# A change to a kernel

A Trainium2 kernel in Tile for eight cores. Each change is traced through the code before it is run; then its result is given, and at the end why.

## The inputs

From the reference program:

~~~python
kernel_name = 'mk_decoder_preln_d1_seqx_r8_e9bd60'
~~~

The reference program's inputs, by name, type and shape, before any split over the cores:

~~~text
x: bfloat16 [16, 56, 512]
ctx_4096: bfloat16 [16, 1500, 512]
L0_attn_wq: bfloat16 [512, 512]
L0_attn_wk: bfloat16 [512, 128]
L0_attn_wv: bfloat16 [512, 128]
L0_attn_wo: bfloat16 [512, 512]
L0_xattn_Wq_d: bfloat16 [512, 64]
L0_xattn_W_qk: bfloat16 [64, 512]
L0_xattn_Wkv_d: bfloat16 [512, 32]
L0_xattn_Wv_u: bfloat16 [32, 512]
L0_ffn_gate: bfloat16 [8, 16]
L0_ffn_kernel: bfloat16 [512, 512]
L0_ffn_bias: bfloat16 [512]
L0_ffn_lora_A: bfloat16 [16, 32, 512]
L0_ffn_lora_B: bfloat16 [16, 512, 32]
L0_ffn_lora_A_shared: bfloat16 [32, 512]
L0_ffn_lora_B_shared: bfloat16 [512, 32]
~~~

## The kernel

This version passes the check below. Lines that stand in the diff are not repeated here, as marked.

~~~python
import concourse.bass as bass
import concourse.tile as tile
from concourse import mybir
from concourse.masks import make_identity
BF = mybir.dt.bfloat16
F32 = mybir.dt.float32
AF = mybir.ActivationFunctionType
OP = mybir.AluOpType
AX = mybir.AxisListType
CORES = ("core_a", "core_b", "hbm")
S = 56
D = 512
NK = 1500
NP = 125
NT = 12
EPS = 1e-5
def input_shard_spec():
    return {
        "x": (CORES, None, None),
        "ctx_4096": (CORES, None, None),
        "L0_ffn_gate": (CORES, None),
    }
def bc(ap, n):
    return ap.unsqueeze(1).to_broadcast([ap.shape[0], n, *ap.shape[1:]])
def kernel(tc, ins, outs):
    nc = tc.nc
    x, ctx = ins["x"], ins["ctx_4096"]
    out = outs[0]
    wq, wk, wv, wo = (ins["L0_attn_w" + c] for c in "qkvo")
    wqd, wqk = ins["L0_xattn_Wq_d"], ins["L0_xattn_W_qk"]
    wkvd, wvu = ins["L0_xattn_Wkv_d"], ins["L0_xattn_Wv_u"]
    gate, kern, bias = ins["L0_ffn_gate"], ins["L0_ffn_kernel"], ins["L0_ffn_bias"]
    la, lb = ins["L0_ffn_lora_A"], ins["L0_ffn_lora_B"]
    las, lbs = ins["L0_ffn_lora_A_shared"], ins["L0_ffn_lora_B_shared"]
    with (
        tc.sbuf_pool(name="w", bufs=1) as W,
        tc.sbuf_pool(name="a", bufs=1) as A,
        tc.sbuf_pool(name="r", bufs=3) as R,
        tc.psum_pool(name="ps", bufs=2) as P,
# ... lines 40 to 97 stand in the diff
            nc.gpsimd.affine_select(
                out=mneg[64 * b : 64 * b + 64],
                in_=mneg[64 * b : 64 * b + 64],
                compare_op=OP.is_ge,
                fill=-1e30,
                base=0,
# ... lines 104 to 153 stand in the diff
                    qkv[:, 0, rep * 128 : rep * 128 + 128],
                    wq_r[:, rep, k],
                    xnT[:, k],
# ... lines 157 to 189 stand in the diff
                            sp[64 * b : 64 * b + S, a2, e * 224 : e * 224 + 224],
                            kT[32 * a : 32 * a + 32, e, 64 * b : 64 * b + S],
                            qT[32 * a : 32 * a + 32, :, 64 * b : 64 * b + S],
                            start=False,
                            stop=True,
                            tile_position=(32 * a, 64 * b),
                            skip_group_check=True,
                        )
            nc.scalar.activation(
                pS[:, 4 * half : 4 * half + 4].rearrange("p (a e) r i -> p a (e r i)", e=2),
                sp[:, :, 0:448],
# ... lines 201 to 272 stand in the diff
                qx_p[:, m], wqk2[:, m].rearrange("k t j l -> k (t j l)"), cqT[:], start=True, stop=True
            )
# ... lines 275 to 287 stand in the diff
                        tp[:, t, k, 0:NP],
# ... lines 289 to 299 stand in the diff
                    nc.tensor.matmul(cn[:, t], cT[:, t, k], wkvd_s[:, k], start=k == 0, stop=k == 3)
            nc.vector.tensor_copy(
                ckv[b][:, 2 * p : 2 * p + 2],
                cn[:].unsqueeze(2).to_broadcast([128, 2, 2, 32]),
            )
            ct = P.tile([128, 128], BF, tag="tp")
            nc.tensor.transpose(
# ... lines 307 to 455 stand in the diff
~~~

## The check

Each version is built for the chip and then run in the instruction-level simulator with its race detector on. The run must end, and the outputs must be finite and agree with the reference within bounds. A version can fail by a data race, a semaphore race, a deadlock, NaN or inf, wrong values, a read of memory that it has not written, or a refusal by the build. The simulator fills memory that was never written with NaN and refuses most reads of bytes that still belong to an earlier tile. Tile gives a tile its slot at its first write; tiles of one tag take their slots in the order in which the code first writes them, while other ready work may be reordered; a deadlock over slots is found when the kernel is built. The race detector takes semaphore waits and drains, with what follows from them, as order. Queue order serves between TensorE's matmuls and transposes, except in the row-tile case below; on another engine it does not order a compute instruction's write after an earlier compute instruction's read, whatever the distance. It also counts as data races, when nothing orders them, two engines on one PSUM bank and 32-partition quadrant, reads included; two matmuls from different row tiles of one tiling mode into one bank and quadrant; and two Pool instructions in which different Q7 cores both read or both write the same 16 partitions, the cores being counted from each operand's start partition. A wait on an engine's compute instruction covers its earlier compute instructions. Most reads of SBUF or PSUM bytes last written under another tensor's name are refused, padding included.

## Change 1, to the kernel above

~~~diff
--- before.py
+++ after.py
@@ -40,58 +40,43 @@
         tc.psum_pool(name="pq", bufs=1) as Q,
     ):
         xt = A.tile([128, D], BF, name="xt")
-        nc.sync.dma_start(xt[0:S], x[0])
+        nc.vector.memset(xt[96:128], 0.0)
+        xf = x.flatten_outer() if hasattr(x, "flatten_outer") else x.rearrange("b i d -> (b i) d")
+        nc.sync.dma_start(xt[0:64], xf[0:64])
         nc.scalar.dma_start(xt[64 : 64 + S], x[1])
-        nc.gpsimd.dma_start(xt[S:64], x[0, 0:8])
-        nc.gpsimd.dma_start(xt[64 + S : 128], x[0, 0:8])
         wq_s = W.tile([128, 4, D], BF, name="wq_s")
         wk_s = W.tile([128, 4, 128], BF, name="wk_s")
         wv_s = W.tile([128, 4, 128], BF, name="wv_s")
         wo_s = W.tile([128, 4, D], BF, name="wo_s")
+        nc.sync.dma_start(wk_s[:], wk.rearrange("(p k) n -> p k n", k=4))
         nc.sync.dma_start(wq_s[:], wq.rearrange("(p k) n -> p k n", k=4))
-        nc.sync.dma_start(wk_s[:], wk.rearrange("(p k) n -> p k n", k=4))
-        nc.sync.dma_start(wv_s[:], wv.rearrange("(p k) n -> p k n", k=4))
+        nc.scalar.dma_start(wv_s[:], wv.rearrange("(p k) n -> p k n", k=4))
+        nc.scalar.preload_act_table_set("natural_log_exp_and_others")
         wkvd_s = W.tile([128, 4, 32], BF, name="wkvd_s")
-        nc.gpsimd.dma_start(wkvd_s[:], wkvd.rearrange("(k p) n -> p k n", k=4))
+        nc.sync.dma_start(wkvd_s[:], wkvd.rearrange("(k p) n -> p k n", k=4))
         cx = [A.tile([128, NT, D], BF, name=f"cx{b}") for b in range(2)]
         def load_ctx(eng, b, t0, t1):
             eng.dma_start(
                 cx[b][:NP, t0:t1], ctx[b].rearrange("(p t) d -> p t d", t=NT)[:, t0:t1]
             )
         load_ctx(nc.sync, 0, 0, 4)
-        nc.sync.dma_start(wo_s[:], wo.rearrange("(p k) n -> p k n", k=4))
-        wqd_s = W.tile([128, 4, 64], BF, name="wqd_s")
-        nc.gpsimd.dma_start(wqd_s[:], wqd.rearrange("(k p) n -> p k n", k=4))
-        wqk_s = W.tile([64, D], BF, name="wqk_s")
-        nc.gpsimd.dma_start(wqk_s[:], wqk[:, :])
         load_ctx(nc.sync, 0, 4, 8)
+        nc.sync.dma_start(wo_s[:], wo.rearrange("(k p) n -> p k n", k=4))
         load_ctx(nc.sync, 0, 8, 12)
         load_ctx(nc.sync, 1, 0, 6)
         load_ctx(nc.sync, 1, 6, 12)
         kern_s = W.tile([128, 4, D], BF, name="kern_s")
-        nc.sync.dma_start(kern_s[:], kern.rearrange("(k p) n -> p k n", k=4))
         la_s = W.tile([128, 4, D], BF, name="la_s")
         nc.sync.dma_start(la_s[:], la.rearrange("(k n) r i -> (n r) k i", k=4))
         lb_s = W.tile([128, 64, 32], BF, name="lb_s")
         nc.sync.dma_start(lb_s[:], lb.rearrange("n (a b) r -> (n a) b r", a=8))
-        aa = W.tile([64, D], BF, name="aa")
-        nc.gpsimd.dma_start(aa[32:64], las[:, :])
-        bs_s = W.tile([128, 4, 32], BF, name="bs_s")
-        nc.gpsimd.dma_start(bs_s[:], lbs.rearrange("(k p) r -> p k r", k=4))
-        wvu_s = W.tile([128, D], BF, name="wvu_s")
-        for c in range(4):
-            nc.gpsimd.dma_start(wvu_s[32 * c : 32 * c + 32], wvu[:, :])
-        bias_s = W.tile([128, D], BF, name="bias_s")
-        nc.gpsimd.dma_start(bias_s[:], bias[:].unsqueeze(0).to_broadcast([128, D]))
-        g4 = W.tile([4, 4], BF, name="g4")
-        nc.gpsimd.dma_start(g4[:], gate[:, :].rearrange("o (k n) -> (o n) k", n=4))
-        g16 = W.tile([16, 1], BF, name="g16")
-        nc.gpsimd.dma_start(g16[:], gate[:, :].rearrange("o n -> n o"))
-        nc.scalar.preload_act_table_set("natural_log_exp_and_others")
+        nc.sync.dma_start(kern_s[:], kern.rearrange("(k p) n -> p k n", k=4))
         ident = W.tile([128, 128], BF, name="ident")
         make_identity(nc, ident[:])
         eps_t = W.tile([128, 1], F32, name="eps_t")
         nc.vector.memset(eps_t[:], EPS)
+        warm = W.tile([128, D], BF, name="warm")
+        nc.vector.memset(warm[:], 0.0)
         mneg = W.tile([128, S], BF, name="mneg")
         nc.gpsimd.memset(mneg[:], 0.0)
         for b in range(2):
@@ -104,50 +89,75 @@
                 pattern=[[1, S]],
                 channel_multiplier=-1,
             )
+        va = A.tile([128, 8, 17], BF, name="va")
+        nc.gpsimd.memset(va[:], 1.0)
+        zer = W.tile([128, 16, 17], BF, name="zer")
+        nc.gpsimd.memset(zer[:], 0.0)
         par = W.tile([128, 2], F32, name="par")
-        nc.gpsimd.memset(par[:], 0.0)
         par4 = W.tile([128, 4, 2, 16], BF, name="par4")
         nc.vector.tensor_copy(
             par4[:], ident[:].rearrange("p (a e d) -> p a e d", a=4, e=2)
         )
         nc.vector.tensor_reduce(par[:, 0:1], par4[:, :, 0, :], AX.XY, OP.add)
         nc.vector.tensor_reduce(par[:, 1:2], par4[:, :, 1, :], AX.XY, OP.add)
-        identf = W.tile([128, 128], F32, name="identf")
-        nc.vector.tensor_copy(identf[:], ident[:])
-        ones_f = W.tile([128, 64], F32, name="ones_f")
-        nc.vector.memset(ones_f[:], 1.0)
         ones32 = W.tile([128, 32], BF, name="ones32")
-        nc.vector.memset(ones32[:], 1.0)
-        zer = W.tile([128, 272], BF, name="zer")
-        nc.gpsimd.memset(zer[:], 0.0)
+        nc.gpsimd.memset(ones32[:], 1.0)
         cmean = W.tile([128, 128], BF, name="cmean")
         nc.gpsimd.memset(cmean[:], 1.0 / D)
+        cTs = [A.tile([128, 2, 4, 128], BF, name=f"cT{i}") for i in range(3)]
+        for cT in cTs:
+            nc.gpsimd.memset(cT[:, :, :, NP:128], 0.0)
+        wqd_s = W.tile([128, 4, 64], BF, name="wqd_s")
+        nc.gpsimd.dma_start(wqd_s[:], wqd.rearrange("(k p) n -> p k n", k=4))
+        wqk_s = W.tile([64, D], BF, name="wqk_s")
+        nc.gpsimd.dma_start(wqk_s[:], wqk[:, :])
+        g4 = W.tile([4, 4], BF, name="g4")
+        nc.gpsimd.dma_start(g4[:], gate[:, :].rearrange("o (k n) -> (o n) k", n=4))
+        g16 = W.tile([16, 1], BF, name="g16")
+        nc.gpsimd.dma_start(g16[:], gate[:, :].rearrange("o n -> n o"))
+        las_s = W.tile([32, D], BF, name="las_s")
+        nc.gpsimd.dma_start(las_s[:], las[:, :])
+        bs_s = W.tile([128, 4, 32], BF, name="bs_s")
+        nc.gpsimd.dma_start(bs_s[:], lbs.rearrange("(k p) r -> p k r", k=4))
+        wvu_s = W.tile([128, D], BF, name="wvu_s")
+        for c in range(4):
+            nc.gpsimd.dma_start(wvu_s[32 * c : 32 * c + 32], wvu[:, :])
+        bias_s = W.tile([128, D], BF, name="bias_s")
+        nc.gpsimd.dma_start(bias_s[:], bias[:].unsqueeze(0).to_broadcast([128, D]))
+        wm = Q.tile([128, D], F32, tag="tx")
+        for _ in range(9):
+            nc.tensor.matmul(wm[:], warm[:, 0:128], warm[:], start=True, stop=True)
         def stats(src, tag):
+            n = src.shape[0]
             st = R.tile([128, 6], F32, tag="st")
-            nc.vector.bn_stats(st[:], src)
+            nc.vector.bn_stats(st[:n], src)
             mv = R.tile([128, 2], F32, tag="mv")
-            nc.vector.bn_aggr(mv[:], st[:])
+            nc.vector.bn_aggr(mv[:n], st[:n])
             lnv = R.tile([128, 1], F32, tag="lnv")
-            nc.scalar.activation(lnv[:], mv[:, 1:2], AF.Ln, bias=eps_t[:])
+            nc.scalar.activation(lnv[:n], mv[:n, 1:2], AF.Ln, bias=eps_t[:n])
             rs = A.tile([128, 1], F32, name="rs" + tag)
-            nc.scalar.activation(rs[:], lnv[:], AF.Exp, scale=-0.5)
+            nc.scalar.activation(rs[:n], lnv[:n], AF.Exp, scale=-0.5)
             return mv, rs
         mv1, r1 = stats(xt[:], "1")
         xn = A.tile([128, D], BF, name="xn")
         nc.vector.tensor_scalar(xn[:], xt[:], mv1[:, 0:1], r1[:], OP.subtract, OP.mult)
-        xnT_p = Q.tile([128, 4, 128], BF, tag="po")
+        xnT_p = Q.tile([128, 4, 128], BF, tag="pp")
         xnv = xn[:].rearrange("r (p k) -> r k p", k=4)
         for k in range(4):
             nc.tensor.transpose(xnT_p[:, k], xnv[:, k], ident[:])
         xnT = A.tile([128, 4, 128], BF, name="xnT")
         nc.vector.tensor_copy(xnT[:], xnT_p[:])
         wq_r = W.tile([128, 4, 4, 128], BF, name="wq_r")
-        for rep, eng in enumerate((nc.gpsimd.tensor_copy, nc.scalar.copy, nc.scalar.copy, nc.vector.tensor_copy)):
+        for rep, eng in enumerate((nc.scalar.copy, nc.vector.tensor_copy, nc.vector.tensor_copy, nc.gpsimd.tensor_copy)):
             eng(
                 wq_r[:, rep].rearrange("p k (g d) -> p k g d", d=16),
                 wq_s[:].rearrange("p k (g r d) -> p r k g d", r=4, d=16)[:, rep],
             )
         qkv = P.tile([128, 2, 512], F32, tag="sc")
+        for k in range(4):
+            nc.tensor.matmul(qkv[:, 1, 0:128], wk_s[:, k], xnT[:, k], start=k == 0, stop=k == 3)
+        for k in range(4):
+            nc.tensor.matmul(qkv[:, 1, 128:256], xnT[:, k], wv_s[:, k], start=k == 0, stop=k == 3)
         for rep in range(4):
             for k in range(4):
                 nc.tensor.matmul(
@@ -157,33 +167,29 @@
                     start=k == 0,
                     stop=k == 3,
                 )
-        for k in range(4):
-            nc.tensor.matmul(qkv[:, 1, 0:128], wk_s[:, k], xnT[:, k], start=k == 0, stop=k == 3)
-        for k in range(4):
-            nc.tensor.matmul(qkv[:, 1, 128:256], xnT[:, k], wv_s[:, k], start=k == 0, stop=k == 3)
-        qT = A.tile([128, 4, 128], BF, name="qT")
-        nc.scalar.copy(qT[:], qkv[:, 0].rearrange("p (r i) -> p r i", r=4))
         kT = A.tile([128, 2, 128], BF, name="kT")
         for e in range(2):
             nc.vector.tensor_scalar(kT[:, e], qkv[:, 1, 0:128], par[:, e : e + 1], None, OP.mult)
-        va = A.tile([128, 8, 17], BF, name="va")
-        nc.gpsimd.memset(va[:], 1.0)
         nc.vector.tensor_copy(
             va[:, :, 0:16], qkv[:, 1, 128:256].rearrange("p (g d) -> p g d", d=16)
         )
-        oa = Q.tile([128, 16, 17], F32, tag="po")
-        ob = Q.tile([128, 16, 17], F32, tag="pd")
-        oab = [oa, ob]
-        for o in oab:
-            nc.tensor.matmul(o[:], ident[:], zer[:].rearrange("p (h d) -> p h d", d=17), start=True, stop=True)
+        qT = A.tile([128, 4, 128], BF, name="qT")
+        qp = qkv[:, 0].rearrange("p (r i) -> p r i", r=4)
+        nc.scalar.copy(qT[:, 0:2], qp[:, 0:2])
+        nc.vector.tensor_copy(qT[:, 2:4], qp[:, 2:4])
         pS = A.tile([128, 8, 4, S], BF, name="pS")
-        for half in range(2):
+        at = A.tile([128, 32, 16], BF, name="at")
+        aT = A.tile([128, 4, 128], BF, name="aT")
+        x1_p = Q.tile([128, D], F32, tag="pp")
+        nc.tensor.matmul(x1_p[:], ident[:], xt[:], start=True, stop=False)
+        def scores(half):
             sp = P.tile([128, 2, 512], F32, tag="sc")
             for a2 in range(2):
+                nc.tensor.matmul(
+                    sp[:, a2, 0:448], ident[:], bc(mneg[:], 8), start=True, stop=True
+                )
+            for a2 in range(2):
                 a = 2 * half + a2
-                nc.tensor.matmul(
-                    sp[:, a2, 0:448], ident[:], bc(mneg[:], 8), start=True, stop=True
-                )
                 for e in range(2):
                     for b in range(2):
                         nc.tensor.matmul(
@@ -201,72 +207,73 @@
                 AF.Exp,
                 scale=0.25,
             )
-        for g in range(8):
-            for rep in range(4):
-                for b in range(2):
-                    nc.tensor.matmul(
-                        oab[g // 4][64 * b : 64 * b + S, (g % 4) * 4 + rep],
-                        pS[64 * b : 64 * b + S, g, rep],
-                        va[64 * b : 64 * b + S, g],
-                        start=False,
-                        stop=True,
-                        tile_position=(64 * b, 64 * b),
-                        skip_group_check=True,
-                    )
-        den_s = A.tile([128, 32], F32, name="den_s")
-        rec = A.tile([128, 32], F32, name="rec")
-        at = A.tile([128, 32, 16], BF, name="at")
-        for h in range(2):
-            nc.vector.tensor_scalar(
-                den_s[:, 16 * h : 16 * h + 16], oab[h][:, :, 16], 1e-30, None, OP.max
-            )
-            nc.vector.reciprocal(rec[:, 16 * h : 16 * h + 16], den_s[:, 16 * h : 16 * h + 16])
+        def values(half, o):
+            nc.tensor.matmul(o, ident[:], zer[:], start=True, stop=True)
+            for g in range(4 * half, 4 * half + 4):
+                for rep in range(4):
+                    for b in range(2):
+                        nc.tensor.matmul(
+                            o[64 * b : 64 * b + S, (g % 4) * 4 + rep],
+                            pS[64 * b : 64 * b + S, g, rep],
+                            va[64 * b : 64 * b + S, g],
+                            start=False,
+                            stop=True,
+                            tile_position=(64 * b, 64 * b),
+                            skip_group_check=True,
+                        )
+            den = R.tile([128, 16], F32, tag="den")
+            nc.vector.tensor_scalar(den[:], o[:, :, 16], 1e-30, None, OP.max)
+            rec = R.tile([128, 16], F32, tag="rec")
+            nc.vector.reciprocal(rec[:], den[:])
             nc.vector.tensor_tensor(
-                at[:, 16 * h : 16 * h + 16],
-                oab[h][:, :, 0:16],
-                rec[:, 16 * h : 16 * h + 16].unsqueeze(2).to_broadcast([128, 16, 16]),
+                at[:, 16 * half : 16 * half + 16],
+                o[:, :, 0:16],
+                rec[:].unsqueeze(2).to_broadcast([128, 16, 16]),
                 OP.mult,
             )
-        aT_p = P.tile([128, 4, 128], BF, tag="tp")
-        atv = at[:].rearrange("r h d -> r (h d)").rearrange("r (p k) -> r k p", k=4)
-        for k in range(4):
-            nc.tensor.transpose(aT_p[:, k], atv[:, k], ident[:])
-        aT = A.tile([128, 4, 128], BF, name="aT")
-        nc.vector.tensor_copy(aT[:], aT_p[:])
-        x1_p = Q.tile([128, D], F32, tag="po")
-        nc.tensor.matmul(x1_p[:], ident[:], xt[:], start=True, stop=False)
-        for k in range(4):
-            nc.tensor.matmul(x1_p[:], aT[:, k], wo_s[:, k], start=False, stop=k == 3)
-        x1h = A.tile([128, D], BF, name="x1h")
-        nc.scalar.copy(x1h[:], x1_p[:])
-        mv2, r2 = stats(x1_p[:], "2")
-        x1l = A.tile([128, D], BF, name="x1l")
-        nc.vector.tensor_tensor(x1l[:], x1_p[:], x1h[:], OP.subtract)
-        x1T_p = Q.tile([128, 4, 128], BF, tag="pd")
-        for k in range(4):
-            nc.tensor.transpose(x1T_p[:, k], x1h[:, k * 128 : k * 128 + 128], ident[:])
-        x1T = A.tile([128, 4, 128], BF, name="x1T")
-        nc.scalar.copy(x1T[:], x1T_p[:])
-        wm_p = P.tile([128, 64], F32, tag="tp")
+            aT_p = Q.tile([128, 2, 128], BF, tag="tx")
+            for k in range(2):
+                nc.tensor.transpose(
+                    aT_p[:, k],
+                    at[:, 16 * half + 8 * k : 16 * half + 8 * k + 8].rearrange("r h d -> r (h d)"),
+                    ident[:],
+                )
+            nc.vector.tensor_copy(aT[:, 2 * half : 2 * half + 2], aT_p[:])
+            for k in range(2 * half, 2 * half + 2):
+                nc.tensor.matmul(x1_p[:], aT[:, k], wo_s[:, k], start=False, stop=k == 3)
+        scores(0)
+        scores(1)
+        o01 = P.tile([128, 2, 512], F32, tag="sc")
+        for half in range(2):
+            values(half, o01[:, half, 0:272].rearrange("p (h d) -> p h d", d=17))
+        wm_p = Q.tile([128, 64], F32, tag="tx")
         for k in range(4):
             nc.tensor.matmul(wm_p[:], cmean[:], wqd_s[:, k], start=k == 0, stop=k == 3)
         wqdc = W.tile([128, 4, 64], BF, name="wqdc")
         nc.vector.tensor_tensor(wqdc[:], wqd_s[:], bc(wm_p[:], 4), OP.subtract)
-        diag = A.tile([128, 128], F32, name="diag")
-        nc.vector.tensor_scalar(diag[:], identf[:], r2[:], None, OP.mult)
-        cr = P.tile([128, 2, 512], F32, tag="sc")
-        nc.tensor.matmul(cr[0:64, 1, 0:128], ones_f[:], diag[:], start=True, stop=True)
-        for k in range(4):
-            nc.tensor.matmul(cr[0:64, 0, 0:128], wqdc[:, k], x1T[:, k], start=k == 0, stop=k == 3)
-        cq0 = A.tile([64, 128], F32, name="cq0")
-        nc.scalar.copy(cq0[:], cr[0:64, 0, 0:128])
-        cqT = A.tile([64, 128], BF, name="cqT")
-        nc.vector.tensor_tensor(cqT[:], cq0[:], cr[0:64, 1, 0:128], OP.mult)
         wqk2 = W.tile([64, 8, 2, 2, 32], BF, name="wqk2")
         for t in range(2):
             nc.gpsimd.tensor_copy(
                 wqk2[:, :, t], wqk_s[:].rearrange("k (j m l) -> k m j l", j=2, m=8)
             )
+        x1h = A.tile([128, D], BF, name="x1h")
+        nc.scalar.copy(x1h[:, 0:256], x1_p[:, 0:256])
+        nc.scalar.copy(x1h[:, 256:512], x1_p[:, 256:512])
+        mv2, r2 = stats(x1_p[:], "2")
+        x1T_p = Q.tile([128, 4, 128], BF, tag="tx")
+        for k in range(4):
+            nc.tensor.transpose(x1T_p[:, k], x1h[:, k * 128 : k * 128 + 128], ident[:])
+        x1T = A.tile([128, 4, 128], BF, name="x1T")
+        nc.vector.tensor_copy(x1T[:], x1T_p[:])
+        cr = P.tile([128, 2, 512], F32, tag="sc")
+        for k in range(4):
+            nc.tensor.matmul(cr[:, 0, 0:64], x1T[:, k], wqdc[:, k], start=k == 0, stop=k == 3)
+        cqn = A.tile([128, 64], BF, name="cqn")
+        nc.vector.tensor_scalar(cqn[:], cr[:, 0, 0:64], r2[:], None, OP.mult)
+        cqT_p = Q.tile([64, 128], BF, tag="tx")
+        nc.tensor.transpose(cqT_p[:], cqn[:], ident[:])
+        cqT = A.tile([64, 128], BF, name="cqT")
+        nc.vector.tensor_copy(cqT[:], cqT_p[:])
         qx_p = P.tile([128, 8, 128], F32, tag="sc")
         for m in range(8):
             nc.tensor.matmul(
@@ -275,13 +282,13 @@
         qx = A.tile([128, 8, 128], BF, name="qx")
         nc.vector.tensor_copy(qx[:, 0:4], qx_p[:, 0:4])
         nc.scalar.copy(qx[:, 4:8], qx_p[:, 4:8])
+        x1l = A.tile([128, D], BF, name="x1l")
+        nc.vector.tensor_tensor(x1l[:], x1_p[:], x1h[:], OP.subtract)
         ckv = [A.tile([128, NT, 2, 32], BF, name=f"ckv{b}") for b in range(2)]
         ckvT = [A.tile([128, NT // 2, 128], BF, name=f"ckvT{b}") for b in range(2)]
-        cTs = [A.tile([128, 2, 4, 128], BF, name=f"cT{i}") for i in range(3)]
-        for cT in cTs:
-            nc.gpsimd.memset(cT[:, :, :, NP:128], 0.0)
         def ctx_pair(b, p):
             tp = P.tile([128, 2, 4, 128], BF, tag="tp")
+            cT = cTs[(6 * b + p) % 3]
             for t in range(2):
                 for k in range(4):
                     nc.tensor.transpose(
@@ -289,11 +296,7 @@
                         cx[b][:NP, 2 * p + t, k * 128 : k * 128 + 128],
                         ident[:NP, :NP],
                     )
-            cT = cTs[(6 * b + p) % 3]
-            if b == 0 and p % 2:
-                nc.scalar.copy(cT[:, :, :, 0:NP], tp[:, :, :, 0:NP])
-            else:
-                nc.vector.tensor_copy(cT[:, :, :, 0:NP], tp[:, :, :, 0:NP])
+            nc.vector.tensor_copy(cT[:, :, :, 0:NP], tp[:, :, :, 0:NP])
             cn = P.tile([128, 2, 32], F32, tag="tp")
             for t in range(2):
                 for k in range(4):
@@ -307,149 +310,202 @@
                 ct[:], ckv[b][:, 2 * p : 2 * p + 2].rearrange("p t j l -> p (t j l)"), ident[:]
             )
             nc.vector.tensor_copy(ckvT[b][:, p], ct[:])
-        for b in range(2):
-            for p in range(6):
-                ctx_pair(b, p)
         oT = A.tile([128, 4, 128], BF, name="oT")
-        nc.gpsimd.memset(oT[:], 0.0)
-        for b in range(2):
-            po = Q.tile([128, 4, S], F32, tag="po")
-            pd = Q.tile([128, 4, S], F32, tag="pd")
-            for t in range(NT):
-                sp = P.tile([128, 2, 512], F32, tag="sc")
-                for j in range(2):
-                    r0 = 64 * (t % 2) + 32 * j
-                    nc.tensor.matmul(
-                        sp[:NP, j, 0:448],
-                        ckvT[b][r0 : r0 + 32, t // 2, 0:NP],
-                        qx[r0 : r0 + 32, :, 64 * b : 64 * b + S],
-                        start=True,
-                        stop=True,
-                        tile_position=(r0, 0),
-                    )
-                pT = R.tile([128, 16, S], BF, tag="pT", bufs=8)
-                nc.scalar.activation(
-                    pT[:NP].rearrange("p (j m) i -> p j (m i)", j=2),
-                    sp[:NP, :, 0:448],
-                    AF.Exp,
-                    scale=float(32**-0.5),
-                )
-                pTv = pT[:NP].rearrange("p (h c) i -> p c h i", c=4)
+        pps = {}
+        pTs = {}
+        def unit_scores(b, t):
+            sp = P.tile([128, 2, 512], F32, tag="sc")
+            for j in range(2):
+                r0 = 64 * (t % 2) + 32 * j
+                nc.tensor.matmul(
+                    sp[:NP, j, 0:448],
+                    ckvT[b][r0 : r0 + 32, t // 2, 0:NP],
+                    qx[r0 : r0 + 32, :, 64 * b : 64 * b + S],
+                    start=True,
+                    stop=True,
+                    tile_position=(r0, 0),
+                )
+            pT = R.tile([128, 16, S], BF, tag="pT", bufs=10)
+            pTs[b, t] = pT
+            nc.scalar.activation(
+                pT[:NP].rearrange("p (j m) i -> p j (m i)", j=2),
+                sp[:NP, :, 0:448],
+                AF.Exp,
+                scale=float(32**-0.5),
+            )
+        def unit_values(b, t):
+            if t == 0:
+                pp_b = Q.tile([128, 2, 4, S], F32, tag="pp")
+                pps[b] = pp_b
+                nc.tensor.matmul(
+                    pps[b][:], ident[:], warm[:, 0:448].rearrange("p (a h i) -> p a h i", a=2, h=4),
+                    start=True, stop=True,
+                )
+            pT = pTs.pop((b, t))
+            pTv = pT[:NP].rearrange("p (h c) i -> p c h i", c=4)
+            for v in range(2):
                 for c in range(4):
                     nc.tensor.matmul(
-                        po[32 * c : 32 * c + 32],
-                        ckv[b][:NP, t, 0],
+                        pps[b][32 * c : 32 * c + 32, v],
+                        (ckv[b][:NP, t, 0], ones32[:NP])[v],
                         pTv[:, c],
-                        start=t == 0,
-                        stop=t == NT - 1,
+                        start=False,
+                        stop=True,
                         tile_position=(0, 32 * c),
                         skip_group_check=True,
                     )
-                for c in range(4):
-                    nc.tensor.matmul(
-                        pd[32 * c : 32 * c + 32],
-                        ones32[:NP],
-                        pTv[:, c],
-                        start=t == 0,
-                        stop=t == NT - 1,
-                        tile_position=(0, 32 * c),
-                        skip_group_check=True,
-                    )
+        F = {}
+        def ffn_gates():
+            e4 = W.tile([4, 4, 32], BF, name="e4")
+            nc.vector.tensor_copy(e4[:], ident[0:4, 0:4].unsqueeze(2).to_broadcast([4, 4, 32]))
+            e16 = W.tile([16, 16, 8], BF, name="e16")
+            nc.vector.tensor_copy(e16[:], ident[0:16, 0:16].unsqueeze(2).to_broadcast([16, 16, 8]))
+            gg_p = Q.tile([128, 5], F32, tag="tx")
+            nc.tensor.matmul(gg_p[:, 0:4], e4[:].rearrange("n m r -> n (m r)"), g4[:], start=True, stop=True)
+            nc.tensor.matmul(gg_p[:, 4:5], e16[:].rearrange("n m r -> n (m r)"), g16[:], start=True, stop=True)
+            gg = W.tile([128, 5], F32, name="gg")
+            nc.vector.tensor_copy(gg[:], gg_p[:])
+            rsel = W.tile([128, 32], BF, name="rsel")
+            nc.vector.tensor_reduce(
+                rsel[:], ident[:].rearrange("p (n r) -> p r n", n=4), AX.X, OP.max
+            )
+            gAm = W.tile([128, 4, 4, 32], BF, name="gAm")
+            for k in range(4):
+                nc.vector.tensor_scalar(gAm[:, k], bc(rsel[:], 4), gg[:, k : k + 1], None, OP.mult)
+            gBm = W.tile([128, 8], BF, name="gBm")
+            nc.vector.tensor_reduce(
+                gBm[:], ident[:].rearrange("p (n a) -> p a n", n=16), AX.X, OP.max
+            )
+            nc.vector.tensor_tensor(gBm[:], gBm[:], gg[:, 4:5].to_broadcast([128, 8]), OP.mult)
+            wvb = W.tile([128, 4, 128], BF, name="wvb")
+            nc.gpsimd.memset(wvb[:], 0.0)
+            for c in range(4):
+                nc.gpsimd.tensor_copy(
+                    wvb[32 * c : 32 * c + 32, :, 32 * c : 32 * c + 32],
+                    wvu_s[32 * c : 32 * c + 32].rearrange("l (h c d) -> l h c d", c=4, d=32)[:, :, c],
+                )
+            F.update(gAm=gAm, gBm=gBm, wvb=wvb)
+        def ffn_ab():
+            ae_p = Q.tile([128, D], F32, tag="tx")
+            for k in range(4):
+                nc.tensor.matmul(
+                    ae_p[:], F["gAm"][:, k].rearrange("p q r -> p (q r)"), la_s[:, k], start=k == 0, stop=k == 3
+                )
+            aa = W.tile([128, D], BF, name="aa")
+            nc.vector.tensor_copy(aa[:], ae_p[:])
+            be_p = P.tile([128, 16, 8], F32, tag="tp")
+            for s in range(16):
+                nc.tensor.matmul(
+                    be_p[:, s], lb_s[:, 4 * s : 4 * s + 4].rearrange("p q r -> p (q r)"), F["gBm"][:],
+                    start=True, stop=True,
+                )
+            bb = W.tile([128, 16, 8], BF, name="bb")
+            nc.vector.tensor_copy(bb[:], be_p[:])
+            bsT_p = Q.tile([32, 4, 128], BF, tag="tx")
+            for k in range(4):
+                nc.tensor.transpose(bsT_p[:, k], bs_s[:, k], ident[:])
+            bsT = W.tile([32, D], BF, name="bsT")
+            nc.vector.tensor_copy(bsT[:], bsT_p[:].rearrange("r k p -> r (k p)"))
+            F.update(aa=aa, bb=bb, bsT=bsT)
+        wf = W.tile([128, 4, D], BF, name="wf")
+        wc = W.tile([128, 4, D], BF, name="wc")
+        wvc = W.tile([128, 4, D], BF, name="wvc")
+        def ffn_we(k):
+            we_p = P.tile([128, D], F32, tag="tp")
+            nc.tensor.matmul(
+                we_p[:], las_s[:, k * 128 : k * 128 + 128], F["bsT"][:], start=True, stop=True,
+                tile_position=(0, 0),
+            )
+            wev = we_p[:].rearrange("p (a s q) -> p q s a", a=8, q=4)
+            for q in range(4):
+                nc.tensor.matmul(
+                    wev[:, q],
+                    F["aa"][32 * q : 32 * q + 32, k * 128 : k * 128 + 128],
+                    F["bb"][32 * q : 32 * q + 32],
+                    start=False,
+                    stop=True,
+                    tile_position=(32 * q, 0),
+                    skip_group_check=True,
+                )
+            nc.vector.tensor_tensor(wf[:, k], we_p[:], kern_s[:, k], OP.add)
+        def ffn_centre():
+            cm_p = Q.tile([128, D], F32, tag="tx")
+            for k in range(4):
+                nc.tensor.matmul(cm_p[:], cmean[:], wf[:, k], start=k == 0, stop=k == 3)
+            cm = W.tile([128, D], F32, name="cm")
+            nc.vector.tensor_copy(cm[:], cm_p[:])
+            for k in range(4):
+                (nc.gpsimd if k == 3 else nc.vector).tensor_tensor(wc[:, k], wf[:, k], cm[:], OP.subtract)
+            wvT_p = P.tile([128, 4, 128], BF, tag="tp")
+            for k in range(4):
+                nc.tensor.transpose(wvT_p[:, k], F["wvb"][:, k], ident[:])
+            wvT = W.tile([128, 4, 128], BF, name="wvT")
+            nc.vector.tensor_copy(wvT[:], wvT_p[:])
+            F.update(wvT=wvT)
+        def ffn_wvc(k):
+            wv_p = P.tile([128, D], F32, tag="tp")
+            nc.tensor.matmul(wv_p[:], F["wvT"][:, k], wc[:, k], start=True, stop=True)
+            nc.vector.tensor_copy(wvc[:, k], wv_p[:])
+        res = [A.tile([S, D], BF, name=f"res{b}") for b in range(2)]
+        def tail(b):
+            c0 = 64 * b
             rd = R.tile([128, 4, S], F32, tag="rd")
-            nc.vector.reciprocal(rd[:], pd[:])
-            nc.vector.tensor_tensor(oT[:, :, 64 * b : 64 * b + S], po[:], rd[:], OP.mult)
-        e4 = W.tile([4, 4, 32], BF, name="e4")
-        nc.vector.tensor_copy(e4[:], ident[0:4, 0:4].unsqueeze(2).to_broadcast([4, 4, 32]))
-        e16 = W.tile([16, 16, 8], BF, name="e16")
-        nc.vector.tensor_copy(e16[:], ident[0:16, 0:16].unsqueeze(2).to_broadcast([16, 16, 8]))
-        gg_p = P.tile([128, 5], F32, tag="tp")
-        nc.tensor.matmul(gg_p[:, 0:4], e4[:].rearrange("n m r -> n (m r)"), g4[:], start=True, stop=True)
-        nc.tensor.matmul(gg_p[:, 4:5], e16[:].rearrange("n m r -> n (m r)"), g16[:], start=True, stop=True)
-        gg = W.tile([128, 5], F32, name="gg")
-        nc.vector.tensor_copy(gg[:], gg_p[:])
-        gAm = W.tile([128, 4, 32], BF, name="gAm")
-        rsel = W.tile([128, 32], BF, name="rsel")
-        nc.vector.tensor_reduce(
-            rsel[:], ident[:].rearrange("p (n r) -> p r n", n=4), AX.X, OP.max
-        )
-        nc.vector.tensor_tensor(
-            gAm[:], bc(rsel[:], 4), gg[:, 0:4].unsqueeze(2).to_broadcast([128, 4, 32]), OP.mult
-        )
-        gBm = W.tile([128, 8], BF, name="gBm")
-        nc.vector.tensor_reduce(
-            gBm[:], ident[:].rearrange("p (n a) -> p a n", n=16), AX.X, OP.max
-        )
-        nc.vector.tensor_tensor(gBm[:], gBm[:], gg[:, 4:5].to_broadcast([128, 8]), OP.mult)
-        ae_p = P.tile([128, D], F32, tag="tp")
-        for k in range(4):
-            nc.tensor.matmul(ae_p[0:32], gAm[:, k], la_s[:, k], start=k == 0, stop=k == 3)
-        nc.vector.tensor_copy(aa[0:32], ae_p[0:32])
-        be_p = P.tile([128, 64, 8], F32, tag="tp")
-        for o in range(64):
-            nc.tensor.matmul(be_p[0:32, o], lb_s[:, o], gBm[:], start=True, stop=True)
-        bb = W.tile([64, D], BF, name="bb")
-        nc.vector.tensor_copy(
-            bb[0:32].rearrange("r (a o) -> r o a", a=8), be_p[0:32]
-        )
-        bsT_p = P.tile([128, 4, 128], BF, tag="tp")
-        for k in range(4):
-            nc.tensor.transpose(bsT_p[32:64, k], bs_s[:, k], ident[:])
-        nc.vector.tensor_copy(bb[32:64].rearrange("r (k p) -> r k p", k=4), bsT_p[32:64])
-        wf = W.tile([128, 4, D], BF, name="wf")
-        for k in range(4):
-            we_p = P.tile([128, D], F32, tag="tp")
-            nc.tensor.matmul(we_p[:], aa[:, k * 128 : k * 128 + 128], bb[:], start=True, stop=True)
-            nc.vector.tensor_tensor(wf[:, k], we_p[:], kern_s[:, k], OP.add)
-        cm_p = P.tile([128, D], F32, tag="tp")
-        for k in range(4):
-            nc.tensor.matmul(cm_p[:], cmean[:], wf[:, k], start=k == 0, stop=k == 3)
-        cm = W.tile([128, D], F32, name="cm")
-        nc.vector.tensor_copy(cm[:], cm_p[:])
-        wc = W.tile([128, 4, D], BF, name="wc")
-        for k in range(4):
-            nc.vector.tensor_tensor(wc[:, k], wf[:, k], cm[:], OP.subtract)
-        wvb = W.tile([128, 4, 128], BF, name="wvb")
-        nc.gpsimd.memset(wvb[:], 0.0)
-        for c in range(4):
-            nc.vector.tensor_copy(
-                wvb[32 * c : 32 * c + 32, :, 32 * c : 32 * c + 32],
-                wvu_s[32 * c : 32 * c + 32].rearrange("l (h c d) -> l h c d", c=4, d=32)[:, :, c],
-            )
-        wvT_p = P.tile([128, 4, 128], BF, tag="tp")
-        for k in range(4):
-            nc.tensor.transpose(wvT_p[:, k], wvb[:, k], ident[:])
-        wvT = W.tile([128, 4, 128], BF, name="wvT")
-        nc.vector.tensor_copy(wvT[:], wvT_p[:])
-        wvc = W.tile([128, 4, D], BF, name="wvc")
-        for k in range(4):
-            wv_p = P.tile([128, D], F32, tag="tp")
-            nc.tensor.matmul(wv_p[:], wvT[:, k], wc[:, k], start=True, stop=True)
-            nc.vector.tensor_copy(wvc[:, k], wv_p[:])
-        x2_p = P.tile([128, D], F32, tag="tp")
-        y_p = P.tile([128, D], F32, tag="tp")
-        nc.tensor.matmul(x2_p[:], ident[:], x1h[:], start=True, stop=False)
-        nc.tensor.matmul(x2_p[:], ident[:], x1l[:], start=False, stop=True)
-        for k in range(4):
-            nc.tensor.matmul(y_p[:], x1T[:, k], wc[:, k], start=k == 0, stop=False)
-        for k in range(4):
-            nc.tensor.matmul(
-                x2_p[:, k * 128 : k * 128 + 128], oT[:, k], wvb[:, k], start=False, stop=k == 3,
-                skip_group_check=True,
-            )
-        for k in range(4):
-            nc.tensor.matmul(y_p[:], oT[:, k], wvc[:, k], start=False, stop=k == 3)
-        mv3, r3 = stats(x2_p[:], "3")
-        xb = A.tile([128, D], F32, name="xb")
-        nc.vector.tensor_tensor(xb[:], x2_p[:], bias_s[:], OP.add)
-        res = A.tile([128, D], BF, name="res")
-        nc.vector.scalar_tensor_tensor(res[:], y_p[:], r3[:], xb[:], OP.mult, OP.add)
-        every = A.tile([128, 8, D], BF, name="every")
-        with tc.collective(replica_groups=[list(range(8))], shared_outs=[every[:]], sems=1) as cc:
-            (recv,) = cc.sems
-            n = cc.remote_dma_broadcast_einops(
-                every[:], res[:], remote_sem=recv, repeat="R p f -> S p R f"
-            )
-            cc.wait_inc(recv, n, acquire=[every[:]])
+            if b == 0:
+                nc.vector.reciprocal(rd[:], pps[b][:, 1])
+            else:
+                ld = R.tile([128, 4, S], F32, tag="ld")
+                nc.scalar.activation(ld[:], pps[b][:, 1], AF.Ln)
+                nc.scalar.activation(rd[:], ld[:], AF.Exp, scale=-1.0)
+            nc.vector.tensor_tensor(oT[:, :, c0 : c0 + S], pps[b][:, 0], rd[:], OP.mult)
+            x2_p = P.tile([S, D], F32, tag="tp")
+            y_p = P.tile([S, D], F32, tag="tp")
+            nc.tensor.matmul(x2_p[:], ident[:, c0 : c0 + S], x1h[:], start=True, stop=False)
+            nc.tensor.matmul(x2_p[:], ident[:, c0 : c0 + S], x1l[:], start=False, stop=True)
+            for k in range(4):
+                nc.tensor.matmul(y_p[:], x1T[:, k, c0 : c0 + S], wc[:, k], start=k == 0, stop=False)
+            for k in range(4):
+                nc.tensor.matmul(
+                    x2_p[:, k * 128 : k * 128 + 128], oT[:, k, c0 : c0 + S], F["wvb"][:, k],
+                    start=False, stop=True, skip_group_check=True,
+                )
+            for k in range(4):
+                nc.tensor.matmul(y_p[:], oT[:, k, c0 : c0 + S], wvc[:, k], start=False, stop=k == 3)
+            mv3, r3 = stats(x2_p[:], f"3{b}")
+            xb = R.tile([S, D], F32, tag="xb")
+            nc.vector.tensor_tensor(xb[:], x2_p[:], bias_s[:S], OP.add)
+            nc.vector.scalar_tensor_tensor(res[b][:], y_p[:], r3[:S], xb[:], OP.mult, OP.add)
+        every = [A.tile([S, 8, D], BF, name=f"every{b}") for b in range(2)]
         ov = out.rearrange("(r b) i d -> b i r d", b=2)
-        nc.sync.dma_start(ov[0], every[0:S])
-        nc.scalar.dma_start(ov[1], every[64 : 64 + S])
+        work = []
+        for p in range(6):
+            work.append(lambda p=p: ctx_pair(1, p))
+        work += [ffn_gates, ffn_ab]
+        for k in range(4):
+            work.append(lambda k=k: ffn_we(k))
+        work.append(ffn_centre)
+        for k in range(4):
+            work.append(lambda k=k: ffn_wvc(k))
+        for p in range(6):
+            ctx_pair(0, p)
+        with tc.collective(replica_groups=[list(range(8))], shared_outs=[every[0][:], every[1][:]], sems=2) as cc:
+            def gather(b):
+                n = cc.remote_dma_broadcast_einops(
+                    every[b][:], res[b][:], remote_sem=cc.sems[b], repeat="R p f -> S p R f"
+                )
+                cc.wait_inc(cc.sems[b], n, acquire=[every[b][:]])
+            units = [(b, t) for b in range(2) for t in range(NT)]
+            unit_scores(*units[0])
+            unit_scores(*units[1])
+            for u, (b, t) in enumerate(units):
+                unit_values(b, t)
+                if u + 2 < len(units):
+                    unit_scores(*units[u + 2])
+                if work:
+                    work.pop(0)()
+                if (b, t) == (1, 6):
+                    tail(0)
+                    gather(0)
+                    nc.sync.dma_start(ov[0], every[0][:])
+            tail(1)
+            gather(1)
+            nc.sync.dma_start(ov[1], every[1][:])
~~~

### Trace

1. The diff by hunk, without judgement.
- Input hunk: `xt` gets a Vector memset on 96:128 and two loads. Weight loads move queues, `wo_s` changes to `(k p)`, and `aa`'s load, `identf` and `ones_f` go.
- Setup hunk: `warm`, `va`, `zer`, `cTs`, `las_s` and others move or appear. `wm` (Q tag `tx`) takes nine warm-up matmuls. `stats` now slices by `n`.
- qkv hunk: k and v come before q, and `qT` is split over two engines.
- Self-attention hunk: `scores` and `values` become functions. `o01` is in tag `sc`, `aT_p` in `tx`, `x1_p` in `pp`.
- Query hunk: `cr` becomes row-major, and `cqn` and `cqT_p` are new.
- Context hunk: the copies go to Vector only.
- Last hunk: cross-attention units are interleaved with a `work` list. `pps[b]` is in `pp`, `ffn_we` is rewritten with 32-row tiles, and there are per-batch tails and gathers with two semaphores.

2. Are all bytes of `xt` written? Flat `x` has 112 rows, so `xf[0:64]` fills 0:64, `x[1]` fills 64:120 and the memset leaves zeros in 120:128. The load over 96:120 overlaps the memset, and Tile tracks that write-after-write. All 128 rows are finite.

3. Does the PSUM fit? `sc` is 2 slots of 4096 B (4 banks), `tp` is 2 slots of one bank, and `tx` and `pp` take one bank each. That is 8 banks, the full count. `pps[b]` takes 448 × 4 = 1792 B, inside a bank.

4. qkv and scores. In bank 1 of `qkv` the k group (0:128) finishes before the v group's `start` clears the bank's bits, so nothing accumulated is lost. Scalar and Vector both read bank 0 for `qT`; Tile serialises two engines on one bank of a tensor. In `scores` the bank index is `a2` and the row tile is `32 * a` with `a = 2 * half + a2`. One bank therefore sees one 32-row tile plus the full-array mask matmul, which is another tiling mode.

5. `values`. `zer` is [128,16,17], matching `o`'s 272 columns in bank `half` of `o01`. The products sit at (64b, 64b): row tiles 0 and 64 go to different quadrants. Rows 56:64 stay zero, their denominator becomes 1e-30, and 0 × 1e30 is 0. `at` heads 16·half+8k to +8 are columns 128·(2·half+k) to +128, which agrees with `wo_s` as `(k p)`. `x1_p` keeps `pp` to itself throughout.

6. Query path. `cr[:, 0, 0:64]` is x1 times centred Wq. The scale `r2` is per row, so applying it before the transpose is right. `cqT_p` is [64,128] bf16 and the copy reads all of it. `par` loses its memset, but both columns are written by the reductions.

7. Can `pp` deadlock? `unit_values(1, 0)` at u=12 first writes `pps[1]` in the only `pp` slot, while `pps[0]` is last read in `tail(0)`, traced at u=18. Those reads are the `reciprocal` and the multiply into `oT`, and their inputs come only from batch 0's units. They do not need `pps[1]`, and other ready work may be placed ahead of the blocked matmul. The pT ring (10 slots) may fill meanwhile, but the reciprocal does not wait on it. No cycle appears from the dependencies, though it rests on the scheduler moving that work forward.

8. Does the work list end before `tail(0)`? It has 6 + 2 + 4 + 1 + 4 = 17 items, popped at u = 0 to 16. `tail(0)` is at u = 18, so `wc` and `wvc` exist. `x2_p` and `y_p` take the two `tp` slots and both are released by that tail's Vector reads.

9. `unit_values`: the zero matmul sets bits over 448 columns in all quadrants. Later products use `tile_position=(0, 32 * c)` with 125 rows, so there is one row tile and four column tiles in separate quadrants. `unit_scores` writes bank `j` of its slot from one row tile, and a reuse of that slot waits for the Exp. These close.

10. `ffn_ab` shapes. `be_p[:, s]` holds partitions (q r) for o = 4s + q, so `bb[32q + r, s, a]` is B for column a·64 + 4s + q. This matches `"p (a s q) -> p q s a"`. `aa` carries the A rows replicated per q through `gAm`. `wev[:, q]` is [128,16,8], 128 columns, like `bb[32q:32q+32]`. The arithmetic is right.

11. Which row tiles write `we_p`? One slot of `tp` is one bank, [128,512] fp32. The first matmul has `las_s` with 32 rows at `tile_position=(0, 0)` and 128 output partitions. Then for q = 0, 1, 2, 3 come `tile_position=(32 * q, 0)`, with `aa[32 * q : 32 * q + 32, ...]` and `start=False`. Each again covers all 128 partitions of the same bank. For k = 0: (0,0) full width, (0,0) columns q=0, (32,0) q=1, (64,0) q=2, (96,0) q=3.

12. Does anything order them? All use K = 32 and M = 128, one tiling mode. Between q = 0 and q = 1 there is only TensorE queue order; no other engine touches `we_p` until the Vector add after q = 3, so no wait falls between. Queue order does not serve across row tiles. The Trainium skill's PSUM page reports that two TensorE writes from different row tiles of one mode into one bank and quadrant raise a collision, or give silently wrong sums at small widths. Disjoint columns do not help: the rule is bank × quadrant. Further, q = 1 accumulates onto columns the (0,0) matmul of `las_s` wrote, so even the bytes conflict. Tile gives two TensorE instructions queue order only, which is enough except across row tiles. The suspicion stands for every k.

13. Remaining places. `wvb` is memset on Pool and then copied on Pool at start partitions 32c, where other Q7 cores write the same partitions as the memset. A wait is needed there; Tile tracks this write-after-write, but whether it emits the wait is not shown. `wc[:, 3]` on Pool reads only SBUF. Each gather has its own semaphore and destination tile.

14. Weighing. The `pp` order could stop the build only if the scheduler could not move the reciprocal forward, which step 7 does not show. The row-tile conflict in `ffn_we` is certain on every schedule that builds, since no wait can fall among those five matmuls. The forecast is a data race on the bank of `we_p`.

Verdict before the run: it fails with a data race (chance of passing: 8 in 100).

### Result

The version failed with a data race.

~~~text
concourse.bass_interp.WorkerRaceCondition: Worker process crashed during simulation: 1 (exit code 1), 2 (exit code 1), 3 (exit code 1), 4 (exit code 1), 5 (exit code 1), 6 (exit code 1), 7 (exit code 1), 8 (exit code 1)
Worker 1 raised bass_rust.PsumBankConflict: PSUM bank conflict (core 0): PE WRITE(we_p_905) and the earlier PE WRITE(we_p_905) both use PSUM bank 5, partitions 0-31, and nothing orders them: the earlier instruction is PE instruction #990 and engine PE is only synchronized with PE instructions through #976. PSUM collision: two Tensor Engine matmuls from different row tiles (stationary operands at SBUF partitions 0 and 32, tiling mode 32x128) write the same PSUM bank quadrant (partitions 0-127 and 0-127) without ordering. The PE array runs different row tiles of one tiling mode concurrently; on  [cut]
Prior Instruction I-907 :  PE Matmult wait:S[DVE_88]>=81 out=[dt.float32@we_p_905_set:[[512, 128], [4, 16], [64, 8]]] in=[dt.bfloat16@bb_883_set:[[128, 32], [1, 128]], dt.bfloat16@aa_864_set:[[512, 32], [1, 128]]] start_tensor_calc=False stop_tensor_calc=True tile_size=(32, 128) tile_position=(0, 0) ldweights=False  layer=timed_kernel
Current Instruction I-908 :  PE Matmult out=[dt.float32@we_p_905_set+1:[[512, 128], [4, 16], [64, 8]]] in=[dt.bfloat16@bb_883_set+4096:[[128, 32], [1, 128]], dt.bfloat16@aa_864_set+16384:[[512, 32], [1, 128]]] start_tensor_calc=False stop_tensor_calc=True tile_size=(32, 128) tile_position=(32, 0) ldweights=False  layer=timed_kernel
Prior Instruction Traceback:
File "kernel.py", line 504, in kernel
work.pop(0)()
File "kernel.py", line 484, in <lambda>
work.append(lambda k=k: ffn_we(k))
File "kernel.py", line 421, in ffn_we
nc.tensor.matmul(
~~~

## Trying a fix

Steps 11 and 12 found this fault. The prior write of `we_p_905`, I-907 (PE #990), is q = 0 at position (0, 0); the current I-908 is q = 1 at (32, 0), both in mode 32x128 on PSUM bank 5. The repair must form the four products in one row tile.

~~~diff
--- before.py
+++ after.py
@@ -400,6 +400,9 @@
                     start=True, stop=True,
                 )
-            bb = W.tile([128, 16, 8], BF, name="bb")
-            nc.vector.tensor_copy(bb[:], be_p[:])
+            bb = W.tile([128, D], BF, name="bb")
+            nc.vector.memset(bb[:], 0.0)
+            bbv = bb[:].rearrange("p (a s q) -> p q s a", a=8, q=4)
+            for q in range(4):
+                nc.vector.tensor_copy(bbv[32 * q : 32 * q + 32, q], be_p[32 * q : 32 * q + 32])
             bsT_p = Q.tile([32, 4, 128], BF, tag="tx")
             for k in range(4):
@@ -417,15 +420,12 @@
                 tile_position=(0, 0),
             )
-            wev = we_p[:].rearrange("p (a s q) -> p q s a", a=8, q=4)
-            for q in range(4):
-                nc.tensor.matmul(
-                    wev[:, q],
-                    F["aa"][32 * q : 32 * q + 32, k * 128 : k * 128 + 128],
-                    F["bb"][32 * q : 32 * q + 32],
-                    start=False,
-                    stop=True,
-                    tile_position=(32 * q, 0),
-                    skip_group_check=True,
-                )
+            nc.tensor.matmul(
+                we_p[:],
+                F["aa"][:, k * 128 : k * 128 + 128],
+                F["bb"][:],
+                start=False,
+                stop=True,
+                skip_group_check=True,
+            )
             nc.vector.tensor_tensor(wf[:, k], we_p[:], kern_s[:, k], OP.add)
         def ffn_centre():
~~~

Each column of `bb` is zero outside the 32 rows of its q, so one 128-row matmul gives the same sums. It follows the `las_s` matmul in another tiling mode, as the 32-row products follow the mask in `scores`. `bb` grows from 256 to 1024 bytes per partition, a small amount. The build already passed, so a slot deadlock is unlikely; the later tails and two gathers could still hide a second fault. Chance of passing: 80 in 100.

The patched version passed the check.

The pass confirms that one contraction over all 128 rows of `aa` and the block-zeroed `bb` keeps the values and removes the row-tile conflict; it says nothing of a chip, on which the patched version was not run. The patch cures the fault. It gives up the four separate 32-row products of `ffn_we` and adds a Vector `memset` and three more copies. The word "must" before the patch is too strict: the rule would also be met by a PSUM bank of its own for each row tile, or by a wait between the row tiles. The printed code shows no other place to mend.

## Why change 1 failed

The rule goes by bank and quadrant, and TensorE queue order does not order different row tiles of one tiling mode. It comes from the message and from the PSUM page of the Trainium skill. Before the change each `we_p` had a single 64-row matmul, so no second row tile existed. A chip would be harmed: the skill measured error 1004 at 4 or more fp32 columns per matmul, and each of these writes 128.

The trace in hindsight. Steps 11 and 12 decided it and hold. Step 14 is false in "no wait can fall among those five matmuls": the q = 0 matmul, the second of the five, carries `wait:S[DVE_88]>=81`. That wait comes before q = 0 and orders nothing between q = 0 and q = 1, so the finding holds.

Step 7 left a slot deadlock open, resting on the scheduler; the program reached simulation, so the build found none. Step 1 puts `identf` and `ones_f` in the input hunk and `warm` in the setup hunk, while the diff has them the other way round; nothing rests on it.

Step 13 is too wide for c = 0: that copy starts at partition 0 as the `memset` does, so the same Q7 cores write there, and other cores do so only for c = 1 to 3. It also left open a wait between the Pool `memset` and Pool copies of `wvb`. The patched version keeps those lines and passes, so the check has no objection there.

To carry over. When matmuls use different row tiles of one tiling mode, whatever the tile's height, check that they never write one PSUM bank and quadrant without a wait or an explicit drain between them; disjoint columns and queue order are not enough.
